# A change to a kernel

A Trainium2 kernel in raw Bass. Each change is traced through the code before it is run; then its result is given, and at the end why.

## The inputs

From the reference program:

~~~python
kernel_name = 'mk_seq_preln_d2_jaxref_r8_3d6d4e'
~~~

The reference program's inputs, by name, type and shape:

~~~text
L0_attn_x: float32 [1, 2048, 128]
L0_attn_w_qkv: float32 [384, 128]
L0_attn_w_proj: float32 [128, 128]
L0_attn_q_norm_w: float32 [8]
L0_attn_k_norm_w: float32 [8]
L0_ffn_w_freq_real: float32 [128, 128]
L0_ffn_w_freq_imag: float32 [128, 128]
L0_ffn_bias: float32 [128]
L1_attn_Wq: float32 [128, 128]
L1_attn_bq: float32 [128]
L1_attn_Wk: float32 [128, 128]
L1_attn_bk: float32 [128]
L1_attn_Wv: float32 [128, 128]
L1_attn_bv: float32 [128]
L1_attn_Wo: float32 [128, 128]
L1_attn_bo: float32 [128]
L1_attn_stdp: float32 [16]
L1_ffn_Wq: float32 [128, 2560]
L1_ffn_Wkv: float32 [128, 5120]
L1_ffn_Ws: float32 [128, 40]
L1_ffn_Wd: float32 [128, 40]
L1_ffn_Wo: float32 [64, 640]
~~~

## The kernel

This version passes the check below. Parts that the changes do not touch are left out, as marked.

~~~python
from contextlib import ExitStack
import numpy as np
import concourse.bass as bass
from concourse import mybir
F32 = mybir.dt.float32
F32R = mybir.dt.float32r
BF16 = mybir.dt.bfloat16
ALU = mybir.AluOpType
ACT = mybir.ActivationFunctionType
AX = mybir.AxisListType
P = 128
T = 2048
NT = T // P
D = 128
CH = 512
NC = T // CH
TPC = CH // P
H0, D0 = 16, 8
GH = 4
NG = H0 // GH
H1, E1, D1 = 8, 5, 64
TOP = 3
LN_EPS = 1e-5
RMS_EPS = 1e-6
NEG = -1e30
NP0, NP1 = 6, 5
NS = 2
NR = 2
LOW = -3e38
M1 = NT // 2
U1 = NC * M1
ACC = 6
# ... lines 33 to 91 left out
        start, step = u - U1 + first, (last - first) / NT
# ... lines 93 to 120 left out
def paced(preparation, units):
    places = {("q2", 0, c): MAX0[c] for c in range(NC)}
    places |= {("q2", g, NC - 1): units * g + MAX0[-1] for g in range(1, NG)}
    at, knots, costs = 0.0, [(0.0, -30.0)], []
    for step, cost in preparation:
        if step in places:
            knots.append((at, places[step]))
        costs.append(at)
        at += cost
    return [(float(np.interp(a, *zip(*knots))), step) for a, (step, _) in zip(costs, preparation)]
def merge(preparation, units, foreground):
    seq, i = [], 0
    for u in range(2 * units):
        while i < len(preparation) and preparation[i][0] < u / 2:
            seq.append(preparation[i][1])
            i += 1
        seq += foreground(u // 2, u % 2)
    assert i == len(preparation)
    return seq
class Ring:
    def __init__(self, banks, seq, by_dve, by_act):
        self.banks = banks
        self.turn, self.read, self.by_act, self.order = {}, {}, by_act, []
        counts = {True: 0, False: 0}
        for step in seq:
            if step[0] in by_dve + by_act:
                a = step[0] in by_act
                counts[a] += 1
                self.turn[step], self.read[step] = len(self.order), counts[a]
                self.order.append(step)
    def bank(self, step):
        return self.banks[self.turn[step] % len(self.banks)]
def build(nc, A):
    ctx = ExitStack()
    with ctx:
        def sem(name):
            return ctx.enter_context(nc.semaphore(name))
        def sbuf(stack, name, shape, dt=F32):
            return stack.enter_context(nc.sbuf_tensor(name, shape, dt))
        ps = ctx.enter_context(nc.psum_tensor("ps", [P, 8, CH], F32))
# ... lines 161 to 183 left out
        identr = sm("identr", [P, P], F32R)
        maskr = sm("maskr", [P, 2, P], F32R)
# ... lines 186 to 204 left out
        stagev = s0("stagev", [P, 2, NT, GH, 32])
        qT = s0("qT", [P, 2, T], F32R)
        early = ExitStack()
        se = lambda name, shape, dt=F32: sbuf(early, name, shape, dt)
# ... lines 209 to 213 left out
        early.close()
        pbuf0 = s0("pbuf0", [P, NP0, 2, CH])
        xn = s0("xn", [P, NT, D])
        xnT = s0("xnT", [P, T])
# ... lines 218 to 227 left out
        linear.close()
        kM0 = s0("kM0", [P, GH, T], F32R)
        rotating = ExitStack()
        tmp = sbuf(rotating, "tmp", [P, NT, 2 * H0, D0])
        rotating.close()
        kM1 = s0("kM1", [P, GH, T], F32R)
        kM = (kM0, kM1)
        l0.close()
        l1 = ExitStack()
# ... lines 237 to 269 left out
        ranking.close()
        sets.append(operands(1))
        k1T, q1T, q2T, k2T = zip(*sets)
        l1.close()
# ... lines 274 to 301 left out
        s_m = sem("s_m")
        s_sc = sem("s_sc")
        s_exp = sem("s_exp")
        s_av = sem("s_av")
        s_oT = sem("s_oT")
        s_pj = sem("s_pj")
# ... lines 308 to 322 left out
        s_lq = sem("s_lq")
        s_g1 = sem("s_g1")
        s_g2 = sem("s_g2")
        s_whi = sem("s_whi")
        s_wh = sem("s_wh")
        s_gadd = sem("s_gadd")
        s_hik = sem("s_hik")
        s_hiq = sem("s_hiq")
        s_stk = sem("s_stk")
        s_stq = sem("s_stq")
        s_kd = sem("s_kd")
        s_m1 = sem("s_m1")
        s_sc1 = sem("s_sc1")
        s_exp1 = sem("s_exp1")
        s_av1 = sem("s_av1")
        s_den1 = sem("s_den1")
        s_den1s = sem("s_den1s")
        s_oT1 = sem("s_oT1")
        s_onm = sem("s_onm")
        s_z = sem("s_z")
        STEPS0 = [(c, jt) for c in range(NC) for jt in range(TPC * (c + 1))]
        N0 = len(STEPS0)
        LAST0 = [TPC * (c + 1) * (c + 2) // 2 for c in range(NC)]
        def foreground0(u, half):
            if half == 0:
                return [("S", u)] if u < 2 * N0 * NG else []
            seq = []
            k = u // 2 - 2
            if u % 2 == 0 and 0 <= k < N0 * NG:
                seq.append(("V", k))
                if k % N0 + 1 in LAST0:
                    seq.append(("O", k // N0, LAST0.index(k % N0 + 1)))
            k = u // 2 - 4
            if u % 2 and 0 <= k < N0 * NG and k % N0 + 1 in LAST0:
                seq.append(("F", k // N0, LAST0.index(k % N0 + 1)))
            return seq
        def foreground1(u, half):
            seq = [("S", 2 * u + half)] if u < U1 * H1 else []
            if half == 0:
                return seq
            if 0 <= u - 2 < U1 * H1:
                if u % 2:
                    seq += [("V", u - 3), ("V", u - 2)]
                seq.append(("D", u - 2))
                if (u - 1) % M1 == 0:
                    seq.append(("O", (u - 1) // M1 - 1))
            if 0 <= u - 4 < U1 * H1 and (u - 3) % M1 == 0:
                seq.append(("F", (u - 3) // M1 - 1))
            return seq
        after0 = []
        for c in range(NC):
            u = 2 * (N0 * (NG - 1) + LAST0[c] + 3) + 1
            for i, kind in enumerate(("at", "pj", "sd", "ln", "lt", "mix", "sd2", "ln2", "lt2")):
                after0.append((u + 1.8 + 1.6 * i, (kind, c)))
                if c == NC - 1 and kind in ("sd", "sd2"):
                    after0 += [(u + 2.0 + 1.6 * i, ("kv", b)) for b in ((0,) if kind == "sd" else (1, 2))]
            u += 1.8 + 1.6 * 9
            i = 3 * c
            for a, step in enumerate((("lin", i), ("lin", i + 1), ("ex", i), ("el", i), ("lin", i + 2), ("ex", i + 1),
                                      ("el", i + 1), ("ex", i + 2), ("el", i + 2))):
                after0.append((u + 0.8 * a, step))
        after1 = []
        for mc in range(NC * H1 - 1):
            u = M1 * (mc + 1) + 3.6
            after1 += [(u + (0.35 if mc // NC == H1 - 1 else 0.8) * i, ("z", mc, i)) for i in range(TPC + 1)]
        for n in range(NT):
            u = U1 * (H1 - 1) + M1 * (n // TPC + 1) + 3
            after1 += [(u + 3.5 + n % TPC, ("zt", n)), (u + 5 + n % TPC, ("y", n))]
        by_place = lambda steps: sorted(steps, key=lambda p: p[0])
        SEQ0 = merge(by_place(paced(preparation0(), 2 * N0) + after0), 2 * N0 * NG + 36, foreground0)
        NORM = {step: i for i, step in enumerate(
            [s for s in SEQ0 if s[0] in ("sd", "sd2")] + [("sd3", c) for c in range(NC)])}
        assert [s for s in SEQ0 if s[0] in ("pj", "mix")] == [
            ({"sd": "pj", "sd2": "mix"}[s[0]], s[1]) for s in NORM if s[0] != "sd3"]
        SEQ1 = merge(by_place(preparation1() + after1), U1 * H1 + 16, foreground1)
        ring0 = Ring(RING0, SEQ0, ("max", "F", "pj", "mix", "lin"), ("k", "q", "q2", "at", "lt", "lt2"))
# ... lines 399 to 402 left out
        def wait_read(eng, ring, step):
            a, d = (s_read0a, s_read0d) if ring is ring0 else (s_read1a, s_read1d)
            eng.wait_ge(a if step[0] in ring.by_act else d, ring.read[step])
        def wait_turn(eng, ring, step):
            eng.wait_ge(s_turn0 if ring is ring0 else s_turn1, ring.turn[step] + 1)
        def diag(c, jt):
            return max(0, P * (jt - TPC * c))
        SUMS_DVE, SUMS_POOL = [], {}
        for step in SEQ1:
            if step[0] == "proj":
                _, h, n, j = step
                apart = h == 0 and (j == 1 or j == 0 and n < TPC)
                if apart and n % 2 == 0:
                    SUMS_DVE.append(step)
                elif apart or j == 2:
                    SUMS_POOL[step] = len(SUMS_POOL) + 1
        def wait_experts(eng, step):
            _, h, n, j = step
            if step in SUMS_DVE:
                eng.wait_ge(s_gaddv, SUMS_DVE.index(step) + 1)
            else:
                eng.wait_ge(s_gadd, SUMS_POOL[step if step in SUMS_POOL else ("proj", h, n, 2)])
        def wait_chunk_experts(eng, h, c, j):
            for n in (TPC * c + 2, TPC * c + 3):
                if n % 2 or ("proj", h, n, j) in SUMS_DVE:
                    wait_experts(eng, ("proj", h, n, j))
        def ranks(eng, order_after, hs):
            rk = rank[:, :, hs, :]
            for r in range(1, E1):
                lo, hi = slice(0, E1 - r), slice(r, E1)
                b = beats[r][:, :, hs, :]
                order_after(eng.tensor_tensor(rk[:, :, :, lo], rk[:, :, :, lo], b, ALU.add))
                order_after(eng.tensor_tensor(rk[:, :, :, hi], rk[:, :, :, hi], b, ALU.subtract))
            return eng.tensor_scalar(topk[:].rearrange("p n a h e -> p (n a) h e")[:, :, hs, :], rk, TOP - 0.5, None,
                                     ALU.is_lt)
        first, rest = slice(0, GH), slice(GH, H0)
        def heads(i, hs):
            n = hs.stop - hs.start
            hh = slice(H0 * i + hs.start, H0 * i + hs.stop)
            a = qkv[:, :, 0:2 * D].rearrange("p n (h d) -> p n h d", d=D0)[:, :, hh, :]
            w = normw[:, i, :].unsqueeze(1).unsqueeze(1).to_broadcast([P, NT, n, D0])
            cos, sin = (rope[:, :, r, :].unsqueeze(2).to_broadcast([P, NT, n, D0 // 2]) for r in range(2))
            return a, ms[:, :, hh], tmp[:, :, hh, :], w, cos, sin
        def norm_and_rotate(eng, order_after, hs):
            half = D0 // 2
            parts = [heads(i, hs) for i in range(2)]
            for a, m, t, w, cos, sin in parts:
# ... lines 450 to 454 left out
            for a, m, t, w, cos, sin in parts:
                eng.tensor_tensor(t[:, :, :, 0:half], a[:, :, :, 0:half], sin, ALU.mult)
                ins = eng.tensor_tensor(t[:, :, :, half:D0], a[:, :, :, half:D0], sin, ALU.mult)
            order_after(ins)
            for a, m, t, w, cos, sin in parts:
                eng.tensor_tensor(a[:, :, :, 0:half], a[:, :, :, 0:half], cos, ALU.mult)
                ins = eng.tensor_tensor(a[:, :, :, half:D0], a[:, :, :, half:D0], cos, ALU.mult)
            order_after(ins)
            for a, m, t, w, cos, sin in parts:
                eng.tensor_tensor(a[:, :, :, 0:half], a[:, :, :, 0:half], t[:, :, :, half:D0], ALU.subtract)
                ins = eng.tensor_tensor(a[:, :, :, half:D0], a[:, :, :, half:D0], t[:, :, :, 0:half], ALU.add)
            return ins
        def by_expert(queue, eng, mc, i):
            h, c = mc // NC, mc % NC
            if i < TPC:
                n = TPC * c + i
                eng.tensor_tensor(onm[:, i], on[:, i, :].unsqueeze(1).to_broadcast([P, E1, D1]),
                                  topk[:, n, 0, h, :].unsqueeze(2).to_broadcast([P, E1, D1]),
                                  ALU.mult).then_inc(s_onm, 1)
            if i:
                n = TPC * c + i - 1
                queue.wait_ge(s_onm, TPC * mc + i)
                eng.tensor_tensor(z[:, n], z[:, n], onm[:, i - 1], ALU.add).then_inc(s_z, 1)
        block = ctx.enter_context(nc.Block())
        @block.sync
        def _(sp):
            sp.dma_start(x[:], A["x"].rearrange("(n p) d -> p n d", p=P)).then_inc(s_load, 16)
            sp.dma_start(ident[:], A["ident"]).then_inc(s_load, 16)
            sp.dma_start(wqkv[:], A["wqkvT"]).then_inc(s_load, 16)
            sp.dma_start(normw[:, 0, :], A["qnw"].partition_broadcast(P)).then_inc(s_load, 16)
            sp.dma_start(normw[:, 1, :], A["knw"].partition_broadcast(P)).then_inc(s_load, 16)
            sp.dma_start(rope[:], A["rope"].rearrange("(n p) a f -> p n a f", p=P)).then_inc(s_load, 16)
            sp.dma_start(masks[:], A["masks"].rearrange("a p q -> p a q")).then_inc(s_load, 16)
            sp.dma_start(wproj[:], A["wprojT"]).then_inc(s_load, 16)
            sp.dma_start(dft[:], A["dft"].rearrange("a p q -> p a q")).then_inc(s_load, 16)
            sp.dma_start(wfreq[:, 0, :], A["wre"]).then_inc(s_load, 16)
            sp.dma_start(wfreq[:, 1, :], A["wim"]).then_inc(s_load, 16)
            sp.dma_start(bias0[:], A["bias0"].partition_broadcast(P)).then_inc(s_load, 16)
            for i, name in enumerate(["lWq", "lWk", "lWv", "lWo"]):
                sp.dma_start(wlin[:, i, :], A[name]).then_inc(s_load1, 16)
            for i, name in enumerate(["lbk", "lbv", "lbo"]):
                sp.dma_start(blin[:, i, :], A[name].partition_broadcast(P)).then_inc(s_load1, 16)
            sp.dma_start(bqcol[:], A["lbq"].rearrange("(p a) -> p a", a=1)).then_inc(s_load1, 16)
            sp.dma_start(stdp[:, 0, :], A["stdp"].partition_broadcast(P)).then_inc(s_load1, 16)
            sp.dma_start(blockm[:], A["blockm"]).then_inc(s_load1, 16)
            sp.dma_start(wgate[:, 0, :], A["Wd"]).then_inc(s_load1, 16)
            sp.dma_start(wgate[:, 1, :], A["Ws"]).then_inc(s_load1, 16)
            for i in range(3):
                r = min(P, E1 * D1 - P * i)
                sp.dma_start(wout[0:r, i, :], A["Wo"][P * i:P * i + r, :]).then_inc(s_load1, 16)
            sp.dma_start(fold[:], A["fold"]).then_inc(s_load1, 16)
            sp.wait_ge(s_sc, 2 * N0 * NG)
            for h in range(H1):
                if h:
                    sp.wait_ge(s_wh, 3 * h)
                c0 = h * E1 * D1
                sp.dma_start(wraw[:, 0, :], A["Wq"][:, c0:c0 + E1 * D1]).then_inc(s_w, 16)
                for i in range(2):
                    c1 = i * H1 * E1 * D1 + c0
                    sp.dma_start(wraw[:, 1 + i, :], A["Wkv"][:, c1:c1 + E1 * D1]).then_inc(s_w, 16)
            out_v = A["out"].rearrange("(n p) d -> p n d", p=P)
            for c in range(NC):
                wait_read(sp, ring1, ("y", TPC * (c + 1) - 1))
                sp.dma_start(out_v[:, TPC * c:TPC * (c + 1), :], x[:, TPC * c:TPC * (c + 1), :]).then_inc(s_out, 16)
            sp.wait_ge(s_out, 16 * NC)
        @block.tensor
        def _(pe):
            def transpose_tiles(src, ready, count):
                for c in range(NC):
                    pe.wait_ge(ready, count(c))
                    for i in range(TPC):
                        n = TPC * c + i
                        mm = pe.transpose(ps[:, c, P * i:P * (i + 1)], src[:, n, :], ident[:])
                    mm.then_inc(s_tp, 1)
            pe.wait_ge(s_load, 16 * 12)
            transpose_tiles(xn, s_xn, lambda c: c + 1)
            for n in range(NT):
# ... lines 532 to 534 left out
                pe.matmul(ps[:, 4 + n % 4, 0:3 * D], xnT[:, P * n:P * (n + 1)], wqkv[:],
                          start=True, stop=True).then_inc(s_qkv, 1)
            pe.wait_ge(s_qkvev, NT)
            pe.wait_ge(s_const, 1)
            pe.matmul(ps[:, 0, 0:P], wfreq[:, 0, :], dft[:, 0, :], start=True, stop=False)
            pe.matmul(ps[:, 0, 0:P], wfreq[:, 1, :], dft[:, 1, :], start=False, stop=True)
            pe.matmul(ps[:, 1, 0:P], wfreq[:, 1, :], dft[:, 0, :], start=True, stop=False)
            pe.matmul(ps[:, 1, 0:P], wfreq[:, 0, :], ndft[:], start=False, stop=True).then_inc(s_mixw, 1)
            pe.wait_ge(s_mixc, 1)
            pe.matmul(ps[:, 2, 0:P], ab[:, 0, :], dft[:, 0, :], start=True, stop=False)
            pe.matmul(ps[:, 2, 0:P], ab[:, 1, :], ndft[:], start=False, stop=True).then_inc(s_mixw, 1)
            pe.wait_ge(s_mixc, 2)
            def take(ring, step):
                turn = ring.turn[step]
                if turn >= len(ring.banks):
                    wait_read(pe, ring, ring.order[turn - len(ring.banks)])
                return ring.bank(step)
            def chunk_transposes(ring, step, src, rows=P):
                b = take(ring, step)
                for i in range(TPC):
                    mm = pe.transpose(ps[0:rows, b, P * i:P * (i + 1)], src(i), ident[:])
                return mm
            def key_values(c):
                pe.wait_ge(s_exp, 2 * N0 * NG)
                pe.wait_ge(s_lind, 3 * (c + 1))
                for n in range(TPC * c, TPC * (c + 1)):
                    mm = pe.matmul(ps[:, 0, 0:D + 2], kf[:, n, :], vf[:, n, :], start=n == 0, stop=n == NT - 1)
                return mm
            for step in SEQ0:
                kind = step[0]
# ... lines 565 to 569 left out
                elif kind in ("q", "q2"):
                    _, g, c = step
                    pe.wait_ge(s_stageq, g + 1)
                    if kind == "q2":
                        pe.wait_ge(s_m, NC * g + c + 1)
                    chunk_transposes(ring0, step, lambda i: stageq[:, TPC * c + i, :, :].rearrange(
                        "p h r -> p (h r)")).then_inc(s_turn0, 1)
                elif kind == "max":
                    _, g, c, i, b, h, n = step
                    bank = take(ring0, step)
                    wait_read(pe, ring0, ("q", g, c))
                    wait_read(pe, ring0, ("k", g, b))
                    w = P * (i + 1) if b == c else CH
                    it = TPC * c + i
                    for a in range(n):
                        mm = pe.matmul(ps[:, bank, w * a:w * (a + 1)], qT[:, g % 2, P * it:P * (it + 1)],
                                       kM[g % 2][:, h + a, CH * b:CH * b + w], start=a == 0, stop=True,
                                       skip_group_check=n > 1)
                    if n > 1:
                        mm = pe.matmul(ps[:, bank, 0:w * n].rearrange("p (a k) -> p a k", a=n)[:, :, w - P:w], identr[:],
                                       maskr[:, 0, :].unsqueeze(1).to_broadcast([P, n, P]),
                                       start=False, stop=True, skip_group_check=True)
                    mm.then_inc(s_turn0, 1)
                elif kind == "S":
                    u = step[1]
                    g, (c, jt) = u // (2 * N0), STEPS0[u // 2 % N0]
                    off = diag(c, jt)
                    if u >= NS:
                        pe.wait_ge(s_exp, u - NS + 1)
                    wait_read(pe, ring0, ("q2", g, c))
                    wait_read(pe, ring0, ("k", g, c))
                    for i in range(2):
                        h = 2 * (u % 2) + i
                        b = 2 * (u % NS) + i
                        mm = pe.matmul(ps[:, b, off:CH], kM[g % 2][:, h, P * jt:P * (jt + 1)],
                                       qT[:, g % 2, CH * c + off:CH * (c + 1)], start=True, stop=jt < TPC * c)
                        if jt >= TPC * c:
                            mm = pe.matmul(ps[:, b, off:off + P], identr[:], maskr[:, 1, :], start=False, stop=True)
                    mm.then_inc(s_sc, 1)
                elif kind == "V":
                    k = step[1]
                    g, (c, jt) = k // N0, STEPS0[k % N0]
                    off = diag(c, jt)
                    pe.wait_ge(s_stagev, g + 1)
                    pe.wait_ge(s_exp, 2 * k + 2)
                    if jt == 0 and g * NC + c:
                        pe.wait_ge(s_oT, g * NC + c)
                    for h in range(GH):
                        u = 2 * k + h // 2
                        mm = pe.matmul(ps[32 * h:32 * h + 32, ACC, off:CH], stagev[:, g % 2, jt, h, :],
                                       pbuf0[:, u % NP0, h % 2, off:CH], start=jt == 0, stop=jt == TPC * (c + 1) - 1,
                                       tile_position=(0, 32 * h))
                    mm.then_inc(s_av, 1)
                elif kind == "F":
                    _, g, c = step
                    m = g * NC + c
                    pe.wait_ge(s_oT, m + 1)
                    chunk_transposes(ring0, step,
                                     lambda i: oT[:, m % 2, P * i:P * (i + 1)]).then_inc(s_turn0, 1)
                elif kind in ("at", "lt", "lt2"):
                    c = step[1]
                    if kind == "at":
                        wait_read(pe, ring0, ("F", NG - 1, c))
                    else:
                        pe.wait_ge(s_xn, NC + NORM["sd" if kind == "lt" else "sd2", c] + 1)
                    chunk_transposes(ring0, step, lambda i: xn[:, TPC * c + i, :]).then_inc(s_turn0, 1)
                elif kind == "lin":
# ... lines 637 to 640 left out
                    if i % 3 == 0:
                        mm = pe.matmul(ps[:, b, :], wlin[:, 0, :], xnT[:, CH * (i // 3):CH * (i // 3 + 1)],
                                       start=True, stop=True)
                    else:
                        for a in range(2):
                            n = TPC * (i // 3) + 2 * (i % 3 - 1) + a
                            mm = pe.matmul(ps[:, b, 2 * D * a:2 * D * (a + 1)], xnT[:, P * n:P * (n + 1)],
                                           wlin[:, 1:3, :].rearrange("p a d -> p (a d)"), start=True, stop=True)
                    mm.then_inc(s_turn0, 1)
                elif kind == "kv":
                    key_values(step[1])
                elif kind in ("pj", "mix"):
# ... lines 653 to 655 left out
                    for i in range(TPC):
                        n = TPC * c + i
                        mm = pe.matmul(ps[:, b, P * i:P * (i + 1)], xnT[:, P * n:P * (n + 1)],
                                       (wproj if kind == "pj" else mix)[:], start=True, stop=True)
                    mm.then_inc(s_turn0, 1)
            items = 3 * NC
            key_values(NC - 1).then_inc(s_lin, 1)
            pe.wait_ge(s_lind, items + 1)
            def numerators(c):
                if c >= 1:
                    pe.wait_ge(s_lden, c)
                for i in range(TPC):
                    n = TPC * c + i
                    pe.matmul(ps[:, c, P * i:P * (i + 1)], qfT[:, P * n:P * (n + 1)], bd[:, 0, :],
                              start=True, stop=True)
                    mm = pe.matmul(ps[:, 5, H0 * i:H0 * (i + 1)], qfT[:, P * n:P * (n + 1)], bsum[:],
                                   start=True, stop=True)
                mm.then_inc(s_lin, 1)
            def output(c):
# ... lines 675 to 681 left out
                for i in range(TPC):
                    n = TPC * c + i
                    mm = pe.matmul(ps[:, 6 + c % 2, P * i:P * (i + 1)], aT[:, P * n:P * (n + 1)], wlin[:, 3, :],
                                   start=True, stop=True)
                mm.then_inc(s_pj, 1)
            def transposes3(c):
                pe.wait_ge(s_xn, NC + NORM["sd3", c] + 1)
                for i in range(TPC):
                    mm = pe.transpose(ps[:, c, P * i:P * (i + 1)], xn[:, TPC * c + i, :], ident[:])
                mm.then_inc(s_tp, 1)
            def logits(c):
                pe.wait_ge(s_xnT, NC + c + 1)
                for i in range(TPC):
                    n = TPC * c + i
                    mm = pe.matmul(ps[:, 4 + c, 80 * i:80 * (i + 1)], xnT[:, P * n:P * (n + 1)],
                                   wgate[:, :, :].rearrange("p a f -> p (a f)"), start=True, stop=True)
                mm.then_inc(s_g1, 1)
            for c in range(NC + 1):
# ... lines 700 to 711 left out
            for step in SEQ1:
                kind = step[0]
                if kind == "proj":
# ... lines 715 to 717 left out
                    pe.wait_ge(s_xl, n // TPC + 1)
                    o, t = ps[:, bank, 0:E1 * D1], slice(P * n, P * (n + 1))
                    pe.matmul(o, xh[:, t], wh[:, j, :], start=True, stop=False)
                    pe.matmul(o, xh[:, t], wl[:, j, :], start=False, stop=False)
                    pe.matmul(o, xl[:, t], wh[:, j, :], start=False, stop=True).then_inc(s_turn1, 1)
                elif kind == "t":
                    _, h, c, w = step
# ... lines 725 to 727 left out
                elif kind in ("dif", "max"):
# ... lines 729 to 732 left out
                    if kind == "dif":
                        pe.wait_ge(s_kd, NC // 2 * h + p + 1)
                        keys = kd[:, p, :]
                    else:
                        keys = k1T[h % 2][:, CH * (2 * p + 1):CH * (2 * p + 2)]
                    pe.matmul(ps[:, bank, :], q1T[h % 2][:, P * it:P * (it + 1)], keys,
                              start=True, stop=True).then_inc(s_turn1, 1)
                elif kind == "q2":
                    _, h, c = step
                    pe.wait_ge(s_m1, NC * h + c + 1)
                    chunk_transposes(ring1, step, lambda i: sq2[:, i, 0:D1 + 1], D1 + 1).then_inc(s_turn1, 1)
                elif kind == "S":
                    s = step[1]
                    u, i = s // 2, s % 2
                    h, c, m = u // U1, u % U1 // M1, u % M1
                    if s >= NS:
                        pe.wait_ge(s_exp1, s - NS + 1)
                    wait_read(pe, ring1, ("q2", h, c))
                    t = slice(P * (2 * m + i), P * (2 * m + i + 1))
                    q = slice(CH * c, CH * (c + 1))
                    pe.matmul(ps[:, i, :], k1T[h % 2][:, t], q1T[h % 2][:, q], start=True, stop=False)
                    pe.matmul(ps[:, i, :], k2T[h % 2][0:D1 + 1, t], q2T[h % 2][0:D1 + 1, q],
                              start=False, stop=True).then_inc(s_sc1, 1)
                elif kind == "V":
                    u = step[1]
                    h, c, m = u // U1, u % U1 // M1, u % M1
                    pe.wait_ge(s_exp1, 2 * u + 2)
                    if h == 0 and c == 0:
                        wait_experts(pe, ("proj", 0, 2 * m + 1, 2))
                    if m == 0 and h * NC + c:
                        pe.wait_ge(s_oT1, h * NC + c)
                    for i in range(2):
                        mm = pe.matmul(ps[64 * i:64 * i + 64, ACC, :], h_v[:, h % 2, 2 * m + i, :],
                                       pbuf1[:, u % NP1, i, :], start=m == 0, stop=m == M1 - 1,
                                       tile_position=(0, 64 * i))
                    mm.then_inc(s_av1, 1)
                elif kind == "F":
# ... lines 770 to 773 left out
                    for i in range(TPC):
                        t = slice(P * i, P * (i + 1))
                        pe.matmul(ps[:, bank, D1 * i:D1 * (i + 1)], oT[:, m % 2, t], fold[:],
                                  start=i == 0, stop=True, skip_group_check=True)
                    for i in range(TPC):
                        t = slice(P * i, P * (i + 1))
                        o = ps[:, bank, TPC * D1 + i:TPC * D1 + i + 1]
                        mm = pe.matmul(o, den[:, m % 2, 0, t], ones[:], start=False, stop=True, skip_group_check=True)
                    mm.then_inc(s_turn1, 1)
                elif kind == "zt":
# ... lines 784 to 801 left out
        def _(act):
            msg = ms[:].rearrange("p n (a h) -> p n a h", a=2)
            act.wait_ge(s_mv, 1)
            nc.scalar.activation(std[:], meanvar[:, :, 1], ACT.Sqrt, bias=eps[:, 0:1]).then_inc(s_std, 1)
            for c in range(NC):
                act.wait_ge(s_tp, c + 1)
                nc.scalar.activation(xnT[:, CH * c:CH * (c + 1)], ps[:, c, :], ACT.Copy).then_inc(s_xnT, 1)
            for n in range(NT):
                act.wait_ge(s_qkv, n + 1)
                nc.scalar.activation(qkv[:, n, :], ps[:, 4 + n % 4, 0:3 * D], ACT.Copy).then_inc(s_qkvev, 1)
            act.wait_ge(s_ms, 1)
            nc.scalar.activation(msg[:, :, :, 0:GH], msg[:, :, :, 0:GH], ACT.Sqrt, bias=eps[:, 1:2],
                                 scale=1.0 / D0).then_inc(s_rms, 1)
            act.wait_ge(s_mixw, 1)
            nc.scalar.activation(ab[:], ps[:, 0:2, 0:P], ACT.Copy).then_inc(s_mixc, 1)
            act.wait_ge(s_mixw, 2)
            nc.scalar.activation(mix[:], ps[:, 2, 0:P], ACT.Copy, scale=1.0 / D).then_inc(s_mixc, 1)
            act.wait_ge(s_load1, 16 * 16)
            nc.scalar.activation(stdp[:, 1, :], stdp[:, 0, :], ACT.Exp, scale=-1.0).then_inc(s_lina, 1)
            act.wait_ge(s_pconst, 1)
            for step in SEQ0:
                kind = step[0]
                if kind in ("k", "q", "q2"):
                    _, g, c = step
                    wait_turn(act, ring0, step)
                    if g >= 2:
                        act.wait_ge(s_sc, 2 * N0 * (g - 1))
                    b = ring0.bank(step)
                    if kind == "k":
                        if g == 1:
                            act.wait_ge(s_pconst, 2)
                        for h in range(GH):
                            rows = slice(32 * h, 32 * h + 32)
                            ins = nc.scalar.activation(kM[g % 2][rows, h, CH * c:CH * (c + 1)], ps[rows, b, :],
                                                       ACT.Copy)
                        ins.then_inc(s_read0a, 1)
                    else:
                        nc.scalar.activation(qT[:, g % 2, CH * c:CH * (c + 1)], ps[:, b, :],
                                             ACT.Copy).then_inc(s_read0a, 1)
                elif kind == "S":
                    u = step[1]
                    off = diag(*STEPS0[u // 2 % N0])
                    act.wait_ge(s_sc, u + 1)
                    if u >= NP0:
                        act.wait_ge(s_av, (u - NP0) // 2 + 1)
                    b = 2 * (u % NS)
                    nc.scalar.activation(pbuf0[:, u % NP0, :, off:CH], ps[:, b:b + 2, off:CH], ACT.Exp,
                                         scale=float(D0) ** -0.5).then_inc(s_exp, 1)
                elif kind == "O":
                    _, g, c = step
                    m = g * NC + c
                    act.wait_ge(s_av, N0 * g + LAST0[c])
                    if m >= 2:
                        wait_turn(act, ring0, ("F", (m - 2) // NC, (m - 2) % NC))
                    nc.scalar.activation(oT[:, m % 2, :], ps[:, ACC, :], ACT.Copy).then_inc(s_oT, 1)
                elif step == ("rest", 0):
                    act.wait_ge(s_ms, 2)
                    nc.scalar.activation(msg[:, :, :, GH:], msg[:, :, :, GH:], ACT.Sqrt, bias=eps[:, 1:2],
                                         scale=1.0 / D0).then_inc(s_rms, 1)
                elif kind in ("at", "lt", "lt2"):
                    c = step[1]
                    wait_turn(act, ring0, step)
                    nc.scalar.activation(xnT[:, CH * c:CH * (c + 1)], ps[:, ring0.bank(step), :],
                                         ACT.Copy).then_inc(s_read0a, 1)
                elif kind == "ex":
                    i = step[1]
                    if i % 3 == 0:
                        wait_read(act, ring0, ("lin", i))
                    else:
                        act.wait_ge(s_lq, i - i // 3)
                    w = 2 * D if i % 3 else CH
                    nc.scalar.activation(lt[:, i % 2, 0, 0:w], lt[:, i % 2, 0, 0:w], ACT.Exp).then_inc(s_lina, 1)
            def cast_weights(h):
                act.wait_ge(s_w, 48 * (h + 1))
                for j in range(3):
                    if h:
                        wait_turn(act, ring1, ("proj", h - 1, NT - 1, j))
                    nc.scalar.activation(wh[:, j, :], wraw[:, j, :], ACT.Copy).then_inc(s_whi, 1)
            cast_weights(0)
            def tokens(c):
                act.wait_ge(s_tp, NC + c + 1)
                q = slice(CH * c, CH * (c + 1))
                nc.scalar.activation(xh[:, q], ps[:, c, :], ACT.Copy)
                nc.scalar.activation(xnT[:, q], ps[:, c, :], ACT.Copy).then_inc(s_xnT, 1)
# ... lines 886 to 893 left out
            for c in range(NC):
                act.wait_ge(s_g1, c + 1)
                nc.scalar.activation(gate[:, TPC * c:TPC * (c + 1)].rearrange("p n a h e -> p (n a h e)"),
                                     ps[:, 4 + c, 0:80 * TPC], ACT.Exp, scale=-1.0).then_inc(s_g2, 1)
            for step in SEQ1:
                kind = step[0]
# ... lines 900 to 916 left out
                elif kind == "t":
                    _, h, c, w = step
                    wait_turn(act, ring1, step)
                    if h >= 2:
                        act.wait_ge(s_sc1, 2 * U1 * (h - 1))
                    rows, q = slice(0, D1 if w == 1 else P), slice(CH * c, CH * (c + 1))
                    if w == 2:
                        nc.scalar.activation(q2T[h % 2][0:D1, q], ps[0:D1, ring1.bank(step), :], ACT.Copy)
                    nc.scalar.activation((k1T, k2T, q1T)[w][h % 2][rows, q],
                                         ps[rows, ring1.bank(step), :], ACT.Copy).then_inc(s_read1a, 1)
                elif kind == "dif":
                    i = SLOT1[step[1:]]
# ... lines 929 to 938 left out
                elif kind == "S":
                    s = step[1]
                    u, i = s // 2, s % 2
                    act.wait_ge(s_sc1, s + 1)
                    if u >= NP1 and i == 0:
                        act.wait_ge(s_av1, u - NP1 + 1)
                        act.wait_ge(s_den1, u - NP1 + 1)
                    nc.scalar.activation(pbuf1[:, u % NP1, i, :], ps[:, i, :], ACT.Exp,
                                         scale=float(D1) ** -0.5).then_inc(s_exp1, 1)
                elif kind == "O":
                    m = step[1]
# ... lines 950 to 963 left out
        def _(dve):
            v = nc.vector
            order = [0]
            def link(ins):
                order[0] += 1
                ins.then_inc(s_dve, 1)
                dve.wait_ge(s_dve, order[0])
            def statistics(first, count):
                for n in range(first, first + count):
                    ins = v.bn_stats(stats[:, n, :], x[:, n, :])
                link(ins)
                for n in range(first, first + count):
                    ins = v.bn_aggr(meanvar[:, n, :], stats[:, n, :])
                ins.then_inc(s_mv, 1)
            def norm(first, count):
                for n in range(first, first + count):
                    ins = v.tensor_scalar(xn[:, n, :], x[:, n, :], meanvar[:, n, 0:1], rstd[:, n:n + 1],
                                          ALU.subtract, ALU.mult)
                    if n % TPC == TPC - 1:
                        ins.then_inc(s_xn, 1)
# ... lines 984 to 990 left out
            norm(0, NT)
            v.tensor_copy(identr[:], ident[:])
            v.tensor_copy(maskr[:], masks[:])
            v.memset(maskb[:, 0:CH - P], 0.0)
            v.tensor_copy(maskb[:, CH - P:CH], masks[:, 0, :])
            v.tensor_scalar(ndft[:], dft[:, 1, :], -1.0, None, ALU.mult).then_inc(s_const, 1)
            dve.wait_ge(s_qkvev, NT)
            def squares(hs):
                for i in range(2):
                    a, _, t, _, _, _ = heads(i, hs)
                    ins = v.tensor_tensor(t, a, a, ALU.mult)
                link(ins)
                for i in range(2):
                    _, m, t, _, _, _ = heads(i, hs)
                    ins = v.tensor_reduce(m, t, AX.X, ALU.add)
                ins.then_inc(s_ms, 1)
# ... lines 1007 to 1014 left out
            for step in SEQ0:
# ... lines 1016 to 1044 left out
                elif kind == "max":
# ... lines 1046 to 1048 left out
                    sc = ps[:, ring0.bank(step), 0:w * n]
                    if b == c and n == 1:
                        v.tensor_tensor_reduce(sc, sc, maskb[:, CH - w:CH], 1.0, LOW, ALU.add, ALU.max,
                                               accum_out=mxp[:, i, h, b:b + 1]).then_inc(s_read0d, 1)
# ... lines 1053 to 1064 left out
                elif kind == "F":
                    _, g, c = step
                    wait_turn(dve, ring0, step)
                    if g or c:
                        wait_read(dve, ring0, ("F", g, c - 1) if c else ("F", g - 1, NC - 1))
                    o = ps[:, ring0.bank(step), :].rearrange("p (n h r) -> p n h r", n=TPC, h=GH)
                    link(v.reciprocal(rden[:].unsqueeze(3), o[:, :, :, D0:D0 + 1]))
                    dst = xn[:, TPC * c:TPC * (c + 1), 32 * g:32 * (g + 1)].rearrange("p n (h d) -> p n h d", d=D0)
                    v.tensor_tensor(dst, o[:, :, :, 0:D0], rden[:].unsqueeze(3).to_broadcast([P, TPC, GH, D0]),
                                    ALU.mult).then_inc(s_read0d, 1)
                elif kind in ("pj", "mix"):
                    c = step[1]
                    xc = x[:, TPC * c:TPC * (c + 1), :]
                    wait_turn(dve, ring0, step)
                    if kind == "mix":
                        dve.wait_ge(s_b0, c + 1)
                    v.tensor_tensor(xc, ps[:, ring0.bank(step), :].rearrange("p (n d) -> p n d", n=TPC), xc,
                                    ALU.add).then_inc(s_read0d, 1)
                    wait_read(dve, ring0, step)
                    statistics(TPC * c, TPC)
                elif kind in ("ln", "ln2"):
                    c = step[1]
                    wait_read(dve, ring0, ("at" if kind == "ln" else "lt", c))
                    dve.wait_ge(s_rstd, NORM["sd" + kind[2:], c] + 1)
                    norm(TPC * c, TPC)
                elif kind == "lin":
                    i = step[1]
                    wait_turn(dve, ring0, step)
                    if i == 0:
                        dve.wait_ge(s_stagev, NG)
                        dve.wait_ge(s_sc, 2 * N0 * (NG - 1))
                        dve.wait_ge(s_load1, 16 * 16)
                        v.memset(vf[:, :, D:D + 1], 1.0)
                        v.memset(vf[:, :, D + 1:D + 2], 0.0)
                    if i >= 2:
                        dve.wait_ge(s_lind, i - 1)
                    b = ring0.bank(step)
                    if i % 3 == 0:
                        v.tensor_scalar(lt[:, i % 2, 0, :], ps[:, b, :], bqcol[:, 0:1], 0.0, ALU.add, ALU.min)
                        v.tensor_scalar(lt[:, i % 2, 1, :], ps[:, b, :], bqcol[:, 0:1], 0.0, ALU.add,
                                        ALU.max).then_inc(s_read0d, 1)
                        continue
                    n = TPC * (i // 3) + 2 * (i % 3 - 1)
                    kv = ps[:, b, :].rearrange("p (n a d) -> p n a d", n=2, a=2)
                    z0, z1 = (lt[:, i % 2, a, 0:2 * D].rearrange("p (n d) -> p n d", n=2) for a in range(2))
                    bk, bv = (blin[:, a, :].unsqueeze(1).to_broadcast([P, 2, D]) for a in range(2))
                    v.tensor_tensor(z1, kv[:, :, 0, :], bk, ALU.add)
                    v.tensor_tensor(vf[:, n:n + 2, 0:D], kv[:, :, 1, :], bv, ALU.add).then_inc(s_read0d, 1)
                    wait_read(dve, ring0, step)
                    link(v.tensor_scalar(z0, z1, 0.0, None, ALU.min))
                    v.tensor_scalar(z1, z1, 0.0, None, ALU.max).then_inc(s_lq, 1)
                elif kind == "el":
                    i = step[1]
                    dve.wait_ge(s_lina, i + 2)
                    if i % 3 == 0:
# ... lines 1120 to 1139 left out
            def quotients(c):
                dve.wait_ge(s_lin, 2 + c)
                ld = lden[:, c % 2]
                v.tensor_scalar(ld, ps[:, 5, 0:TPC * H0].rearrange("p (n h) -> p n h", n=TPC), 1e-6, None,
                                ALU.add).then_inc(s_lden, 1)
                dve.wait_ge(s_lden, c + 1)
                link(v.reciprocal(ld, ld))
                v.tensor_tensor(a_n[:, TPC * c:TPC * (c + 1), :].rearrange("p n (h d) -> p n h d", d=D0),
                                ps[:, c, :].rearrange("p (n h d) -> p n h d", n=TPC, h=H0),
                                ld.unsqueeze(3).to_broadcast([P, TPC, H0, D0]), ALU.mult).then_inc(s_lind, 1)
            def residual(c):
                dve.wait_ge(s_pj, c + 1)
                dve.wait_ge(s_bo, c + 1)
                xc = x[:, TPC * c:TPC * (c + 1), :]
                ins = v.tensor_tensor(xc, ps[:, 6 + c % 2, :].rearrange("p (n d) -> p n d", n=TPC), xc, ALU.add)
                ins.then_inc(s_res, 1)
                dve.wait_ge(s_res, c + 1)
                statistics(TPC * c, TPC)
# ... lines 1158 to 1167 left out
            def gates(h):
                cols = gate[:, :, :, h, :]
                link(v.reciprocal(cols, cols))
                link(v.tensor_tensor(cols, cols, topk[:, :, :, h, :], ALU.mult))
            def sum_experts(step):
                _, h, n, j = step
                wait_read(dve, ring1, step)
                v.tensor_reduce(h_qk[:, j, n, :], gt[:, n % 2, j].rearrange("p e d -> p d e"), AX.X,
                                ALU.add).then_inc(s_gaddv, 1)
# ... lines 1177 to 1183 left out
            for step in SEQ1:
                kind = step[0]
                if kind == "gates":
                    dve.wait_ge(s_sig, 1)
                    dve.wait_ge(s_pconst, 3)
                    link(ranks(v, link, slice(0, 1)))
                    gates(0)
                elif kind == "ranks":
                    ranks(v, link, slice(*step[1:])).then_inc(s_rank, 1)
                elif kind == "gate":
                    dve.wait_ge(s_rank, 1 if step[1] < 4 else 2)
# ... lines 1195 to 1270 left out
        def _(pool):
            g_ = nc.gpsimd
            order = [0]
            def link(ins):
                order[0] += 1
                ins.then_inc(s_pool, 1)
                pool.wait_ge(s_pool, order[0])
# ... lines 1278 to 1286 left out
            def deviation(step):
                tiles = slice(TPC * step[1], TPC * (step[1] + 1))
                pool.wait_ge(s_mv, 2 + NORM[step])
                link(g_.tensor_scalar(rstd[:, tiles], meanvar[:, tiles, 1], LN_EPS, None, ALU.add))
                g_.tensor_tensor(rstd[:, tiles], rstd[:, tiles], power[:], ALU.pow).then_inc(s_rstd, 1)
            for step in SEQ0:
# ... lines 1293 to 1298 left out
                elif step[0] == "stagek":
                    g = step[1]
                    if g >= 2:
                        pool.wait_ge(s_av, N0 * (g - 1))
                    gv = qkv[:, :, 2 * D + 32 * g:2 * D + 32 * (g + 1)].rearrange("p n (h d) -> p n h d", d=D0)
                    g_.tensor_copy(stagev[:, g % 2, :, :, 0:D0], gv).then_inc(s_stagev, 1)
# ... lines 1305 to 1324 left out
            def split_weights(h):
                for j in range(3):
                    pool.wait_ge(s_whi, 3 * h + j + 1)
                    g_.tensor_tensor(wl[:, j, :], wraw[:, j, :], wh[:, j, :].bitcast(F32),
                                     ALU.subtract).then_inc(s_wh, 1)
# ... lines 1330 to 1389 left out
_INPUTS = {
# ... lines 1391 to 1395 left out
_TRANSPOSED = {"wqkvT": "L0_attn_w_qkv", "wprojT": "L0_attn_w_proj", "lWq": "L1_attn_Wq", "lWk": "L1_attn_Wk",
# ... lines 1397 to 1411 left out
def kernel(**inputs):
# ... lines 1413 to 1421 left out
    aps = {k: nc.dram_tensor(f"in_{k}", a.shape, mybir.dt.from_np(a.dtype), kind="ExternalInput").ap()
           for k, a in arrays.items()}
    aps["out"] = nc.dram_tensor("out_0", (T, D), F32, kind="ExternalOutput").ap()
# ... lines 1425 to 1428 left out
~~~

## The check

Each version is built for the chip and then run in the instruction-level simulator with its race detector on. The run must end, and the outputs must be finite and agree with the reference within bounds. A version can fail by a data race, a semaphore race, a deadlock, NaN or inf, wrong values, a read of memory that it has not written, or a refusal by the build. The simulator fills memory that was never written with NaN and refuses most reads of bytes that still belong to an earlier tile.

## Change 1, to the kernel above

~~~diff
--- before.py
+++ after.py
@@ -344,16 +344,17 @@
         N0 = len(STEPS0)
         LAST0 = [TPC * (c + 1) * (c + 2) // 2 for c in range(NC)]
         def foreground0(u, half):
-            if half == 0:
-                return [("S", u)] if u < 2 * N0 * NG else []
             seq = []
+            k = u // 2
+            if (u % 2, half) == (0, 0):
+                if k < N0 * NG:
+                    seq.append(("S", k))
+                if 1 <= k <= N0 * NG:
+                    seq.append(("V", k - 1))
+                    if (k - 1) % N0 + 1 in LAST0:
+                        seq.append(("O", (k - 1) // N0, LAST0.index((k - 1) % N0 + 1)))
             k = u // 2 - 2
-            if u % 2 == 0 and 0 <= k < N0 * NG:
-                seq.append(("V", k))
-                if k % N0 + 1 in LAST0:
-                    seq.append(("O", k // N0, LAST0.index(k % N0 + 1)))
-            k = u // 2 - 4
-            if u % 2 and 0 <= k < N0 * NG and k % N0 + 1 in LAST0:
+            if (u % 2, half) == (1, 1) and 0 <= k < N0 * NG and k % N0 + 1 in LAST0:
                 seq.append(("F", k // N0, LAST0.index(k % N0 + 1)))
             return seq
         def foreground1(u, half):
@@ -371,7 +372,7 @@
             return seq
         after0 = []
         for c in range(NC):
-            u = 2 * (N0 * (NG - 1) + LAST0[c] + 3) + 1
+            u = 2 * (N0 * (NG - 1) + LAST0[c] + 1) + 1
             for i, kind in enumerate(("at", "pj", "sd", "ln", "lt", "mix", "sd2", "ln2", "lt2")):
                 after0.append((u + 1.8 + 1.6 * i, (kind, c)))
                 if c == NC - 1 and kind in ("sd", "sd2"):
@@ -591,20 +592,23 @@
                                        start=False, stop=True, skip_group_check=True)
                     mm.then_inc(s_turn0, 1)
                 elif kind == "S":
-                    u = step[1]
-                    g, (c, jt) = u // (2 * N0), STEPS0[u // 2 % N0]
+                    k = step[1]
+                    g, (c, jt) = k // N0, STEPS0[k % N0]
                     off = diag(c, jt)
-                    if u >= NS:
-                        pe.wait_ge(s_exp, u - NS + 1)
+                    if k:
+                        pe.wait_ge(s_exp, 2 * k)
                     wait_read(pe, ring0, ("q2", g, c))
                     wait_read(pe, ring0, ("k", g, c))
-                    for i in range(2):
-                        h = 2 * (u % 2) + i
-                        b = 2 * (u % NS) + i
-                        mm = pe.matmul(ps[:, b, off:CH], kM[g % 2][:, h, P * jt:P * (jt + 1)],
-                                       qT[:, g % 2, CH * c + off:CH * (c + 1)], start=True, stop=jt < TPC * c)
-                        if jt >= TPC * c:
-                            mm = pe.matmul(ps[:, b, off:off + P], identr[:], maskr[:, 1, :], start=False, stop=True)
+                    keys, queries = slice(P * jt, P * (jt + 1)), slice(CH * c + off, CH * (c + 1))
+                    for h in range(GH):
+                        if jt < TPC * c:
+                            rows = slice(32 * h, 32 * h + 32)
+                            mm = pe.matmul(ps[:, h, :], kM[g % 2][rows, h, keys], qT[rows, g % 2, queries],
+                                           start=True, stop=True, tile_position=(32 * h, 0))
+                        else:
+                            pe.matmul(ps[:, h, off:CH], kM[g % 2][:, h, keys], qT[:, g % 2, queries],
+                                      start=True, stop=False)
+                            mm = pe.matmul(ps[:, h, off:off + P], identr[:], maskr[:, 1, :], start=False, stop=True)
                     mm.then_inc(s_sc, 1)
                 elif kind == "V":
                     k = step[1]
@@ -825,7 +829,7 @@
                     _, g, c = step
                     wait_turn(act, ring0, step)
                     if g >= 2:
-                        act.wait_ge(s_sc, 2 * N0 * (g - 1))
+                        act.wait_ge(s_sc, N0 * (g - 1))
                     b = ring0.bank(step)
                     if kind == "k":
                         if g == 1:
@@ -839,14 +843,14 @@
                         nc.scalar.activation(qT[:, g % 2, CH * c:CH * (c + 1)], ps[:, b, :],
                                              ACT.Copy).then_inc(s_read0a, 1)
                 elif kind == "S":
-                    u = step[1]
-                    off = diag(*STEPS0[u // 2 % N0])
-                    act.wait_ge(s_sc, u + 1)
-                    if u >= NP0:
-                        act.wait_ge(s_av, (u - NP0) // 2 + 1)
-                    b = 2 * (u % NS)
-                    nc.scalar.activation(pbuf0[:, u % NP0, :, off:CH], ps[:, b:b + 2, off:CH], ACT.Exp,
-                                         scale=float(D0) ** -0.5).then_inc(s_exp, 1)
+                    k = step[1]
+                    off = diag(*STEPS0[k % N0])
+                    act.wait_ge(s_sc, k + 1)
+                    if k >= NP0 // 2:
+                        act.wait_ge(s_av, k - NP0 // 2 + 1)
+                    for i in range(2):
+                        nc.scalar.activation(pbuf0[:, (2 * k + i) % NP0, :, off:CH], ps[:, 2 * i:2 * i + 2, off:CH],
+                                             ACT.Exp, scale=float(D0) ** -0.5).then_inc(s_exp, 1)
                 elif kind == "O":
                     _, g, c = step
                     m = g * NC + c
@@ -1092,7 +1096,7 @@
                     wait_turn(dve, ring0, step)
                     if i == 0:
                         dve.wait_ge(s_stagev, NG)
-                        dve.wait_ge(s_sc, 2 * N0 * (NG - 1))
+                        dve.wait_ge(s_sc, N0 * (NG - 1))
                         dve.wait_ge(s_load1, 16 * 16)
                         v.memset(vf[:, :, D:D + 1], 1.0)
                         v.memset(vf[:, :, D + 1:D + 2], 0.0)
~~~

### Trace

**Step 1. The hunks in order.**
- `foreground0`: "S" is now one step per (group, key tile), numbered `k`, at even `u`, half 0. "V" and "O" for `k - 1` follow it at once, and "F" comes at odd `u`, half 1.
- `after0`: the base place loses two key tiles (`+ 3` becomes `+ 1`).
- PE "S": one step fills banks 0 to 3, with 32-row tiles off the diagonal. It waits `s_exp >= 2 * k` and gives one `s_sc` increment.
- ACT "k"/"q"/"q2": the reuse wait becomes `s_sc >= N0 * (g - 1)`.
- ACT "S": two Exp activations per step into `pbuf0` slots `(2k + i) % 6`, each incrementing `s_exp`. The slot wait is on `s_av`.
- DVE "lin" 0: the wait becomes `s_sc >= N0 * (NG - 1)`.

**Step 2. Constants.** `NC` = 4 and `TPC` = 4, so `STEPS0` has 4+8+12+16 = 40 entries. `N0` = 40, `LAST0` = [4, 12, 24, 40], `NG` = 4. Layer 0 has 160 key-tile steps. Formerly "S" ran 320 times; now it runs 160 times.

**Step 3. Schedule.** At u=0 the list gets S0. At u=2 it gets S1, V0. At u=8 it gets S4, V3, O(0,0), since 3+1 is in `LAST0`. At u=318 it gets S159, V158; at u=320 only V159 and O(3,3). F for k=3 needs `u // 2 - 2 == 3` at odd u, so u=11, after O at u=8. F for k=159 falls at u=323. The base place for c=3 is 2*(120+40+1)+1 = 323, so "at" at 324.8 follows F. `merge` covers half-units up to `2*160 + 36` = 356 in u/2 terms as before, and the late steps only moved earlier, so its assertion is not newly threatened by these. The order is sound.

**Step 4. Score banks.** Could S(k) overwrite banks that Exp still reads? S(1) waits `s_exp >= 2`, both Exps of step 0. S(80) waits 160, and S(159) waits 318. ACT gives two increments per step in order, so all four banks have been read. The line `pe.wait_ge(s_exp, 2 * k)` closes it. The accumulator stays in bank 6 and the F, q and k turns use ring banks, whose list is not printed; the old code also used score banks 0 to 3 (`2 * (u % NS) + i`), so the footprint is the same.

**Step 5. `pbuf0` reuse.** Step k=3 writes slots 0 and 1, last used by step 0. The wait is `s_av >= 1`, which V0 supplies. Step 80 waits `s_av >= 78`, meaning V0 to V77 done, and slots 4, 5 were last read by V77. Step 159 waits 157, which covers V156. V(k) waits `s_exp >= 2k + 2` and reads slot `(2k + h // 2) % 6`, matching i = 0 for heads 0, 1 and i = 1 for heads 2, 3; banks `2*i:2*i+2` hold just those heads. On PE, V(k-1) follows S(k), and S(k) needs only Exp(k-1), which needs V(k-4). No cycle arises here.

**Step 6. Diagonal columns.** V reads `off:CH` and Exp writes `off:CH` with the same `diag`. In the non-diagonal branch `off` is 0, so `queries` spans 512 columns and `ps[:, h, :]` is fully written. No unwritten byte is read.

**Step 7. Row tiles.** Rows `32h` to `32h+31` of `kM[.][:, h]` are the ones the ACT "k" step writes, so the dropped rows matter only if nonzero; their clearing lies in left-out lines. The passing code contracted over all rows to get per-head scores from a packed `qT`, which needs those rows zero, so the narrow contraction gives the same sums. Operands start at partition 32h, matching `tile_position=(32 * h, 0)`. The Trainium skill's PSUM page says TensorE writes from different row tiles into one bank collide; here row tile h goes to bank h alone, so the four are disjoint. The next V writes bank 6 only.

**Step 8. O and the accumulator.** O(g,c) waits `s_av >= N0*g + LAST0[c]`. The next chunk's V at `jt == 0` waits `s_oT`. O with m >= 2 waits the turn of F(m-2); chunks last at least four key tiles, and F follows O by three units, so F(m-2) precedes it in the sequence. Ordered.

**Step 9. Every printed wait on `s_sc`.** Its printed increment is `mm.then_inc(s_sc, 1)` in PE "S", now 160 in total; layer 1 uses `s_sc1`. The waits:
- ACT "S": `k + 1`, at most 160. Reachable.
- ACT "k"/"q"/"q2": g=2 gives 40 and g=3 gives 80, the end of groups 0 and 1. Correct for the two-slot `kM` and `qT`.
- DVE "lin" 0: 120. Reachable.
- Sync queue: `sp.wait_ge(s_sc, 2 * N0 * NG)`, which stands before the `for h in range(H1)` weight loop. No hunk touches it. It asks for 320.

Does another line raise `s_sc` to 320? None printed does. The semaphore counts finished score steps, and the rescaled waits in the diff (halved in three places) agree that its total is now 160. A left-out extra source would have had to make the old thresholds wrong.

**Step 10. Waits on `s_exp`.** `key_values` waits `s_exp >= 2 * N0 * NG` = 320. ACT still gives 2 × 160 = 320, so that one is reached. The same expression on `s_sc` is not.

**Step 11. Following the block.** SP stops at 160 of 320. It never issues the `wraw` loads, so `s_w` stays 0. ACT finishes `SEQ0` and enters `cast_weights(0)`, whose `act.wait_ge(s_w, 48 * (h + 1))` asks for 48. ACT stops there, before `tokens`, so the layer 1 steps lack `xh` and `wh`. SP's own output stores come after its wait, so no output is ever written.

**Step 12. Weighing.** The layer 0 schedule, banks, slots and row tiles hold on the printed lines, and no earlier race or illegal operand was found. The sync wait for 320 against a total of 160 is met on every schedule. Forecast: layer 0 attention completes, then SP and ACT wait for ever and the run ends as a deadlock. What remains uncertain is an objection by the builder to the float32r row tiles, which the Trainium skill does not speak of.

Verdict before the run: it deadlocks (chance of passing: 3 in 100).

### Result

The version deadlocked.

~~~text
DeadlockException: Deadlock detected!
simulate(): machine quiescent with 63 timeline(s) still parked — deadlock:
  core 0 I-15327: parked on SemWait { wait: SyncWait { sync_type: semaphore, id: 102, ant_name: Some("s_w"), wait_mode: sem_ge_imm, wait_value: Some(48), wait_reg: None }, receive_overhead_ns: 8 }
  core 0 I-20126: parked on SemWait { wait: SyncWait { sync_type: semaphore, id: 133, ant_name: Some("s_pj"), wait_mode: sem_ge_imm, wait_value: Some(1), wait_reg: None }, receive_overhead_ns: 11 }
  core 0 I-23672: parked on SemWait { wait: SyncWait { sync_type: semaphore, id: 152, ant_name: Some("s_whi"), wait_mode: sem_ge_imm, wait_value: Some(1), wait_reg: None }, receive_overhead_ns: 35 }
[cut]
~~~

## Trying a fix

Steps 9 and 11 found this fault. The parked `s_w` wait for 48 is ACT's `cast_weights(0)`; the `s_whi` wait for 1 is Pool's `split_weights(0)`. SP still asks `s_sc` for 320 of 160. A repair must rescale that threshold to `N0 * NG`.

~~~diff
--- before.py
+++ after.py
@@ -505,5 +505,5 @@
                 sp.dma_start(wout[0:r, i, :], A["Wo"][P * i:P * i + r, :]).then_inc(s_load1, 16)
             sp.dma_start(fold[:], A["fold"]).then_inc(s_load1, 16)
-            sp.wait_ge(s_sc, 2 * N0 * NG)
+            sp.wait_ge(s_sc, N0 * NG)
             for h in range(H1):
                 if h:
~~~

The wait now asks for 160, the count that the last "S" step gives, so it still means that every layer 0 score matmul has finished before `wraw` is loaded. SP then raises `s_w` to 48 and ACT, Pool and the later waits can proceed. The remaining risk is another unscaled `s_sc` wait in a left-out line, or a layer 1 fault or wrong values that the deadlock hid. Neither shows in the printed code. Chance of passing: 89 in 100.

The patched version passed the check.

The run confirms that the one-line rescaling cures the deadlock and that layer 1 then ends with values within bounds; it was not run on a chip. The wait adds no new order and gives up no part of the change. "A repair must rescale that threshold" is too strong: an `s_exp` wait for `2 * N0 * NG`, as in `key_values`, would also end after all scores. The printed code shows no other `s_sc` wait to mend.

## Why change 1 failed

The rule comes from the code: a wait for more than a semaphore's final total never ends. Before the change, 320 "S" steps each gave one increment, so the sync queue's old threshold was met exactly when the last score matmul finished. SP's own wait is not among the printed messages, which are cut; the patch changes that line alone and passes. A chip would hang too; the Trainium skill's page on hangs lists unsatisfiable semaphore waits as a usual cause (not run).

The trace in hindsight. The verdict was right, and step 9 decided it, with step 11 following the block to `s_w`. One phrase in step 9 is false: "halved in three places". Only two `s_sc` waits lost the factor 2, `N0 * (g - 1)` and `N0 * (NG - 1)`; the third changed wait became `k + 1`. The total of 160 does not depend on that. The sentence on a left-out extra source in step 9 is too strong: extra increments ordered after all the counted ones would have left the old thresholds right. In step 5, "S(k) needs only Exp(k-1)" leaves out the two `wait_read` calls of that block, for "q2" and "k"; the patched run met no cycle there.

The patched version keeps the same row tiles, banks and slots, so the doubt in step 12 about the builder refusing the float32r row tiles is settled for build and simulator; a chip was not run. Step 4 rested on an unprinted ring bank list and step 7 on unprinted clearing of `kM` rows.

To carry over. When a change alters how many increments a semaphore gets in all, list every wait on that semaphore on all queues, including the sync queue's DMA gate, and compare each threshold with the new total and with the new count at the event that it stands for.
